# A change to a kernel

A Trainium2 kernel in raw Bass. Each change is traced through the code before it is run; then its result is given, and at the end why.

## The inputs

From the reference program:

~~~python
kernel_name = 'mk_pixart_resid_d1_seqx_r2_48d257'
~~~

The reference program's inputs, by name, type and shape:

~~~text
x: float32 [8, 512, 512]
ctx_1024: float32 [8, 512, 512]
cond_1024: float32 [8, 512]
L0_xcond_fusion_W: float32 [512, 1024]
L0_xcond_fusion_b: float32 [512]
L0_xcond_ln_gamma: float32 [512]
L0_xcond_ln_beta: float32 [512]
L0_ffn_W_fc: float32 [2048, 512]
L0_ffn_ln_w: float32 [2048]
L0_ffn_ln_b: float32 [2048]
L0_ffn_W_proj: float32 [512, 2048]
~~~

## The kernel

This version passes the check below. Parts that the changes do not touch are left out, as marked.

~~~python
from contextlib import ExitStack
import concourse.bass as bass
from concourse import mybir
F32 = mybir.dt.float32
F32R = mybir.dt.float32r
ALU = mybir.AluOpType
ACT = mybir.ActivationFunctionType
AX_X = mybir.AxisListType.X
RADD = bass.bass_isa.ReduceOp.add
NB = 8
S = 512
HID = 2048
L = 4
KC = 4
EPS = 1e-5
# ... lines 16 to 37 left out
NJ = len(JOBS)
JOB = {j: k for k, j in enumerate(JOBS)}
FIRST = [JOB[(b, 0, 0)] for b in range(NB)]
ORDER = [0, 1, None] + list(range(2, NJ))
SLOTS = range(6, len(ORDER) + 5)
TAILS = [(b, d, l) for b, dd, l in JOBS for d in ((0, 1) if l == 0 else (dd,))]
TAIL = {t: n for n, t in enumerate(TAILS)}
def place(t):
    return 2 * (t[0] % 2) + t[1]
def job(s):
    return ORDER[s] if 0 <= s < len(ORDER) else None
def tail(s):
    return None if job(s) is None or job(s) == NJ - 1 else TAIL[JOBS[job(s)]]
def tail_b(s):
    return TAIL[(JOBS[job(s)][0], 1, 0)] if job(s) is not None and JOBS[job(s)][2] == 0 else None
# ... lines 53 to 58 stand in the diff
NORM_SLOT = [("x", -1, 0), ("f", 3, 0), ("b", 3, 0), ("b", 4, 1), ("f", 3, 1)]
FEAT_SLOT = [("x", 1, 1), ("b", 5, 0), ("b", 5, 1), ("x", 1, 0), ("x", -1, 2), ("x", -1, 3), ("b", 4, 2), ("f", 3, 2),
    ("b", 4, 3), ("f", 3, 0), ("f", 3, 1), ("f", 3, 3)]
LOW_SLOT = [("f", 4, 0), ("f", 4, 1), ("b", 5, 0), ("f", 4, 3), ("b", 5, 1), ("x", 1, 1), ("x", 1, 0), ("x", -1, 2),
    ("b", 4, 2), ("x", -1, 3), ("f", 3, 2), ("b", 4, 3)]
STAT_SLOT = [("f", 3, 0), ("b", 3, 0), ("b", 4, 1), ("f", 3, 1)]
INV_SLOT = [("b", 4, 0), ("f", 4, 1), ("f", 3, 0), ("b", 4, 1)]
START_RING = [("x", 0, 0), ("x", 0, 1), ("x", 0, 2), ("x", 0, 3), ("V", 1), ("x", 1, 3), ("x", 1, 1), ("x", 1, 0),
    ("x", 1, 2), ("T", 0, 0), ("T", 0, 1), ("V", 2), ("h", 0, 3), ("T", 1, 0), ("h", 0, 1), ("h", 0, 0), ("W", 1),
    ("T", 1, 1), ("W", 2), ("h", 0, 2), ("W", 3), ("h", 1, 0), ("h", 1, 2), ("T", 3, 1), ("h", 1, 3), ("T", 2, 1),
    ("h", 1, 1), ("T", 2, 0), ("T", 3, 0), ("h", 2, 2), ("h", 2, 0), ("h", 2, 3), ("h", 3, 3), ("h", 2, 1),
    ("h", 3, 2), ("h", 3, 0), ("h", 3, 1), ("G", 0), ("T", 4, 0), ("T", 4, 1), ("h", 4, 2), ("h", 4, 1), ("h", 4, 0),
    ("T", 5, 0), ("h", 4, 3), ("T", 5, 1)]
START_NORM = [("x", 0, 0), ("x", 1, 0), ("h", 0, 1), ("h", 0, 0), ("h", 1, 0), ("h", 1, 1), ("h", 3, 1), ("h", 2, 1),
    ("h", 2, 0), ("h", 3, 0)]
# ... lines 74 to 79 left out
START_STAT = [("h", 0, 0), ("h", 0, 1), ("h", 1, 0), ("h", 1, 1), ("h", 3, 1), ("h", 2, 1), ("h", 2, 0), ("h", 3, 0)]
START_INV = [("h", 0, 0), ("h", 0, 1), ("h", 1, 0), ("h", 1, 1), ("h", 3, 1), ("h", 2, 1), ("h", 2, 0), ("h", 3, 0)]
# ... lines 82 to 85 left out
def order(first, pattern):
    out = list(first)
    for s in SLOTS:
        for who, o, n in pattern:
            if subject(who, s - o) is not None:
                out.append(("x" if who == "x" else "h", subject(who, s - o), n))
    return out
def layer(b):
    return -1 if b[0] == "x" else TAILS[b[1]][2]
SUM_SLOT = 23
ROW_SLOT = (4, 7)
USERS = []
for _u in START_RING:
    USERS += [_u + (0,), _u + (1,)] if _u[0] == "T" else [_u]
for _s in SLOTS:
    if _s == SUM_SLOT:
        USERS.append(("M",))
    if _s in ROW_SLOT:
# ... lines 104 to 109 stand in the diff
            USERS.append(("x" if _who == "x" else "h", _i, _n))
USERS += [("F", _u, _h) for _u in range(4) for _h in (0, 1)]
USERS += [("T", LAST, _n, _i) for _n in (0, 1) for _i in (0, 1)]
BANK = {u: n for n, u in enumerate(USERS)}
T1N = {u: n for n, u in enumerate(u for u in USERS if u[0] == "T")}
T2N = {u: n for n, u in enumerate(u for u in USERS if u[0] in "xh")}
NBACK = len(T2N)
NORMED = {u: n + 1 for n, u in enumerate(u for u in order(START_NORM, NORM_SLOT) if 0 <= layer(u) < 3)}
# ... lines 118 to 125 stand in the diff
    if layer(_u) < 3:
        NTOK.setdefault(_u[:2], len(NTOK))
NTOK_OF = list(NTOK)
ADDS = [sum(4 * (JOBS[j][2] > 0) for j in range(k + 1)) for k in range(NJ)]
BY_ROW = (1, 2)
FOLDED = [l for l in range(1, L) if l not in BY_ROW]
NPREP = 40
PREP0 = 16
ABS0 = 6
MADE = [2 * n if n < 8 else n + 8 for n in range(NPREP)]
def pixart_block(nc, x, wt, cond, fwt, fb, gamma, beta, fct, lnw, lnb, pjt, out):
    wfu = nc.dram_tensor("wfu_scratch", [2, 128, 8, 512], F32, kind="Internal").ap()
    wfc = nc.dram_tensor("wfc_scratch", [128, KC, 4, 512], F32, kind="Internal").ap()
# ... lines 139 to 145 stand in the diff
    def sem(name):
        return ctx.enter_context(nc.semaphore(name))
    ident = sb(ctx, "ident", [128, 128])
    nhalf = sb(ctx, "nhalf", [128, 4])
    ones = sb(ctx, "ones", [128, 1])
    condt = sb(ctx, "condt", [128, L, KC])
    gam = sb(ctx, "gam", [128, KC])
    bet = sb(ctx, "bet", [128, KC])
    asum = sb(ctx, "asum", [128, 32])
    ssum = sb(ctx, "ssum", [128, 2])
    tot = sb(ctx, "tot", [128, 2])
# ... lines 157 to 172 stand in the diff
    gb = sb(ctx, "gb", [128, KC, 2])
    rl = sb(ctx, "rl", [128, NB, 2, 4])
    RAW = []
    sb(p0, "gap", [128, 7, 512])
    for l in range(L):
        sb(p0, f"gap{l}", [128, KC, 512])
        RAW.append(sb(p0, f"RAW{l}", [128, KC, 512]))
    p0.close()
    xbuf = sb(p1, "xbuf", [128, 4, 512])
    raw0 = sb(p1, "raw0", [128, 512])
    stg2 = [sb(p1, f"stg2{i}", [128, 512]) for i in range(2)]
    WH, WL = [], []
    for l in range(L):
        WH.append(sb(p1, f"WH{l}", [128, KC, 512], F32R))
        WL.append(sb(p1, f"WL{l}", [128, KC, 512], F32R))
    AH, AL = {}, {}
    for s in (0, 1, 3, 2):
        AH[s] = sb(p1, f"AH{s}", [128, KC, S], F32R)
# ... lines 191 to 196 stand in the diff
    xbuf1 = sb(p3, "xbuf1", [128, 4, 512])
    p3.close()
    raw = [raw0, sb(p1, "raw1", [128, 512])]
    res = [sb(p1, f"res{i}", [128, 512], F32R) for i in range(3)]
    p1.close()
    xh = [sb(p2, "xh0", [128, KC, S], F32R)]
    wcol = sb(p2, "wcol", [128, NC])
    bcol = sb(p2, "bcol", [128, NC])
    wb = sb(p2, "wb", [128, NC, 4], F32R)
    nmu = sb(p2, "nmu", [128, 2, 4])
    msum = sb(p2, "msum", [128, 2, 2, 4])
    msq = sb(p2, "msq", [128, 2, 4])
    vge = sb(p2, "vge", [128, 2, 4])
    veg = sb(p2, "veg", [128, 2, 4])
    rg = sb(p2, "rg", [128, 2, 4])
# ... lines 212 to 220 left out
    hc = [sb(p2, f"hc{i}", [128, 8, 128]) for i in range(2)]
# ... lines 222 to 226 left out
    xl = [sb(p2, "xl0", [128, KC, S], F32R)]
    x1 = [sb(p2, f"x1{i}", [128, 512]) for i in range(4)]
    xh.append(sb(p2, "xh1", [128, KC, S], F32R))
    xl.append(sb(p2, "xl1", [128, KC, S], F32R))
    gh = [sb(p2, f"gh{i}", [128, S], F32R) for i in range(3)]
    gl = [sb(p2, f"gl{i}", [128, S], F32R) for i in range(3)]
    g = [sb(p2, f"g{i}", [128, S]) for i in range(2)]
    ob = [sb(p2, f"ob{i}", [128, 512]) for i in range(4)]
    acc = [sb(p2, f"acc{i}", [128, S]) for i in range(2)]
    acq = [sb(p2, f"acq{i}", [128, S]) for i in range(2)]
# ... lines 237 to 245 left out
    PS = [ctx.enter_context(nc.psum_tensor(f"ps{i}", [128, 512], F32)) for i in range(8)]
# ... lines 247 to 258 left out
    s_gp, s_fr = sem("s_gp"), sem("s_fr")
    s_bp, s_tot, s_mm, s_t1, s_t2 = sem("s_bp"), sem("s_tot"), sem("s_mm"), sem("s_t1"), sem("s_t2")
    f_fu, f_t1, f_fc, f_pj, f_st, f_cc = (
        sem(n) for n in ("f_fu", "f_t1", "f_fc", "f_pj", "f_st", "f_cc"))
    s_wh, s_y, s_t, s_nt, s_xn, s_ah, s_h, s_abs = (
        sem(n) for n in ("s_wh", "s_y", "s_t", "s_nt", "s_xn", "s_ah", "s_h", "s_abs"))
    s_ph, s_sg, s_gr, s_rc = sem("s_ph"), sem("s_sg"), sem("s_gr"), sem("s_rc")
    f_xh, f_g, f_hi, f_sq, f_ev = (sem(n) for n in ("f_xh", "f_g", "f_hi", "f_sq", "f_ev"))
    s_wd, s_nc, s_cn, s_a, s_sf, s_sc, s_bs, s_ag, s_nm = (
        sem(n) for n in ("s_wd", "s_nc", "s_cn", "s_a", "s_sf", "s_sc", "s_bs", "s_ag", "s_nm"))
    s_al, s_xs, s_xa, s_xm, s_ss, s_th = (
        sem(n) for n in ("s_al", "s_xs", "s_xa", "s_xm", "s_ss", "s_th"))
    s_fo, s_gv, s_ct = sem("s_fo"), sem("s_gv"), sem("s_ct")
    f_sh, f_sp, f_x1, f_b1, f_a1, f_n1, f_xl = (
        sem(n) for n in ("f_sh", "f_sp", "f_x1", "f_b1", "f_a1", "f_n1", "f_xl"))
    f_lo, f_s1, f_mu, f_ms, f_vg, f_v2, f_xb, f_bw, f_bl, f_cs, f_last = (
        sem(n) for n in ("f_lo", "f_s1", "f_mu", "f_ms", "f_vg", "f_v2", "f_xb", "f_bw", "f_bl", "f_cs", "f_last"))
    s_c, s_wp, s_p, s_v, s_rs, s_nb, s_xr, s_xb, s_pp, s_pl = (
        sem(n) for n in ("s_c", "s_wp", "s_p", "s_v", "s_rs", "s_nb", "s_xr", "s_xb", "s_pp", "s_pl"))
    s_w0 = sem("s_w0")
    s_gb, s_ws = sem("s_gb"), sem("s_ws")
    f_rd = sem("f_rd")
    f_ma, f_mp = sem("f_ma"), sem("f_mp")
    f_pl = sem("f_pl")
    f_cbo = sem("f_cbo")
    f_xf, f_r1, f_s2, f_r2, f_sm, f_xc, f_fin = (
        sem(n) for n in ("f_xf", "f_r1", "f_s2", "f_r2", "f_sm", "f_xc", "f_fin"))
# ... lines 286 to 291 stand in the diff
    d_res = [sem(f"d_res{i}") for i in range(3)]
    d_rw, d_row = sem("d_rw"), sem("d_row")
    d_cr, d_cc = sem("d_cr"), sem("d_cc")
    d_fu, d_fc, d_col, d_fb = sem("d_fu"), sem("d_fc"), sem("d_col"), sem("d_fb")
    d_pj = [sem(f"d_pj{i}") for i in range(4)]
    d_hc = [sem(f"d_hc{i}") for i in range(2)]
    d_xr = [sem(f"d_xr{i}") for i in range(3)]
    d_o = [sem(f"d_o{i}") for i in range(4)]
    block = ctx.enter_context(nc.Block())
    def stored(t):
        return 16 * (t[0] // 2 + 1)
    @block.tensor
    def _(e):
        def claim(n):
# ... lines 306 to 308 left out
            if u[0] == "T" and layer(u) == 3:
                e.wait_ge(s_bs, 2 * STATS[("h", u[1], u[2])] - 1 + u[3])
            elif u[0] == "T":
# ... lines 312 to 318 left out
            elif u[0] == "V":
                e.wait_ge(s_rc, BY_ROW.index(u[1]) + 1)
# ... lines 321 to 324 left out
        def shift(l):
# ... lines 326 to 328 left out
            if l in BY_ROW:
                e.wait_ge(s_rc, BY_ROW.index(l) + 1)
            else:
                e.wait_ge(s_fo, KC * FOLDED.index(l) + KC)
# ... lines 333 to 356 left out
        def mm(k, m):
            if k is None:
                return
            b, d, l = JOBS[k]
            s, i = place(JOBS[k]), 4 * k + m
# ... lines 362 to 364 left out
            for q in range(KC):
                if m == 0:
                    e.wait_ge(s_al, LOWS[("x", b, q) if l == 0 else ("h", TAIL[(b, d, l - 1)], q)])
                    if k == JOB[(0, 0, l)]:
                        if l == 0:
                            e.wait_ge(s_w0, q + 1)
                        else:
                            e.wait_ge(s_wh, 4 * l - 3 + q)
                        if (l, q) in WEIGHT_P:
                            e.wait_ge(s_wp, WEIGHT_P.index((l, q)) + 1)
                        else:
                            e.wait_ge(s_wd, WEIGHT_D.index((l, q)) + 1)
                for w, a in ((WH[l], AH[s]), (WL[l], AH[s]), (WH[l], AL[s])):
                    r = e.matmul(GATE[i % 3][:], w[:, q, m * 128:(m + 1) * 128], a[:, q, :], start=(n == 0), stop=(n == 11))
# ... lines 379 to 385 stand in the diff
            if t[2] > 0:
                e.wait_ge(s_v, ADDS[k])
            elif t[1] == 0:
                e.wait_ge(s_sf, 4 * t[0] + 4)
            else:
                e.wait_ge(s_sc, 4 * k + 4)
            for i in range(2):
                n, c = BANK[("T", tau, pr, i)], (2 * pr + i) * 128
                claim(n)
                for m in range(KC):
                    r = e.transpose(RING[n % 5][:, m * 128:(m + 1) * 128], H[s][:, m, c:c + 128], ident[:])
                r.then_inc(s_t1, 1)
        def back(what, idx, m):
            if idx is None or layer((what, idx)) == 3:
# ... lines 400 to 465 left out
        def proj(j):
# ... lines 467 to 471 left out
            if j == 0:
                e.wait_ge(f_x1, 8)
                e.wait_ge(s_bs, 2 * STATS[("h", LAST, 1)])
            for t in range(4):
                if b > 0 and c == 0:
                    e.wait_ge(f_ev, 4 * b - 3 + t)
                for a in (gh, gl):
                    r = e.matmul(PROJ[t][:], a[BUFFER[j]][:, t * 128:(t + 1) * 128], PJ[c], start=(c == 0 and a is gh),
                                 stop=(c == NC - 1 and a is gl))
            r.then_inc(f_pj, 1)
        def proj_left(t):
            for j in range(LEFT, NB * NC):
                e.wait_ge(f_hi, j + 1)
                e.wait_ge(f_lo, j + 1)
                for a in (gh, gl):
                    r = e.matmul(PROJ[t][:], a[BUFFER[j]][:, t * 128:(t + 1) * 128], PJ[j % NC], start=False,
                                 stop=(j == NB * NC - 1 and a is gl))
# ... lines 489 to 572 left out
        for s in SLOTS:
            if s in ROW_SLOT:
                add_rows(ROW_SLOT.index(s))
# ... lines 576 to 608 left out
        tokens(LAST, 0)
        tokens(LAST, 1)
# ... lines 611 to 613 left out
        for j in range(NB * NC):
# ... lines 615 to 618 left out
            if b + 1 < NB and c in FUSE_AT:
                fuse(4 * b + 4 + FUSE_AT.index(c), 0)
            if b + 1 < NB and c - 1 in FUSE_AT:
                fuse(4 * b + 4 + FUSE_AT.index(c - 1), 1)
            if b + 1 < NB and c - 3 == FUSE_AT[3]:
                feat(4 * b + 7)
            if behind(j) is not None:
                proj(behind(j))
            if b + 1 < NB and c - 3 in FUSE_AT[0:3]:
                feat(4 * b + 4 + FUSE_AT.index(c - 3))
        proj_left(0)
        moments(NB - 1)
        proj_left(1)
        proj_left(2)
        proj_left(3)
    @block.scalar
    def _(e):
        def split(l, k):
            e.wait_ge(d_w[l][k], 16)
# ... lines 638 to 643 stand in the diff
            b, d, l = JOBS[k]
            i = 4 * k + m
            c = i % 3
            bias = condt if l == 0 else cnd
            e.wait_ge(s_mm, i + 1)
            if i >= 5 and JOBS[(i - 5) // 4][2] == 0:
                e.wait_ge(s_sc, i - 5 + 1)
            if i >= 5 and JOBS[(i - 5) // 4][2] > 0:
                e.wait_ge(s_v, ADDS[(i - 5) // 4] - 3 + (i - 5) % 4)
            if i == 0:
                e.wait_ge(s_nc, 1)
            if m == 0 and l > 0 and k == JOB[(0, 0, l)]:
                e.wait_ge(s_cn, 2 * l)
            e.activation(yb[i % 5][:], GATE[c][:], ACT.Sigmoid, bias=ncnd[:, l, m:m + 1], scale=-1.0).then_inc(s_y, 1)
            e.activation(GATE[c][:], GATE[c][:], ACT.Tanh, bias=bias[:, l, m:m + 1]).then_inc(s_t, 1)
        def norm(tau, pr):
            if tau is None or layer(("h", tau)) == 3:
                return
            p, w = ("h", tau, pr), NTOK[("h", tau)]
            r = (STATS[p] - 1) % 8
            e.wait_ge(s_nb, SHIFTS[p])
            if w >= 2 and NORMED[p] < NORMED[("h", tau, 1 - pr)]:
                e.wait_ge(s_t2, max(T2N[(*NTOK_OF[w - 2], m)] for m in range(KC)) + 1)
            for i in range(2):
                e.activation(ntok[w % 2][:, 2 * pr + i, :], RING[BANK[("T", tau, pr, i)] % 5][:], ACT.Identity,
                             bias=nbp[:, r, i:i + 1], scale=rsp[:, r, i:i + 1]).then_inc(s_nt, 1)
        def norm_x(b):
            if b is None:
# ... lines 672 to 677 left out
            for i in range(4):
                if b == 0 and i % 2 == 0:
                    e.wait_ge(s_xb, i // 2 + 1)
                e.activation(ntok[w % 2][:, i, :], (xbuf1 if b == 1 else xbuf)[:, i, :], ACT.Identity, bias=nb[:, b % 2, i:i + 1],
                             scale=rs[:, b % 2, i:i + 1]).then_inc(s_xn, 1)
        def feature(what, idx, m):
            if idx is None or layer((what, idx)) == 3:
                return
            u = (what, idx, m)
            n, s = BANK[u] % 5, 2 * (idx % 2) if what == "x" else place(TAILS[idx])
            e.wait_ge(s_t2, T2N[u] + 1)
            if what == "h":
                e.activation(H[s][:, m, :], RING[n][:], ACT.Identity, bias=bet[:, m:m + 1],
# ... lines 691 to 705 left out
        def take_row(l):
            e.wait_ge(s_fr, BY_ROW.index(l) + 1)
# ... lines 708 to 712 left out
            dst = (raw0[0:2, :], xbuf1[0:2, 0, :])[h]
            e.activation(dst, RING[BANK[("G", h)] % 5][0:2, :], ACT.Copy).then_inc(s_gr, 1)
        def sign(n):
            r = MADE[n]
            e.wait_ge(s_pl, n + 1)
            e.wait_ge(d_res[r % 3], 16 * (r // 3))
            e.activation(res[r % 3][:], stg2[n % 2][:], ACT.Sign).then_inc(s_sg, 1)
        def made(s):
            if PREP0 < s <= PREP0 + 8:
                high(s - PREP0 - 1)
            if PREP0 + 8 < s <= PREP0 + NPREP:
                sign(s - PREP0 - 1)
        def sizes(s, i):
            if ABS0 <= s < ABS0 + 16:
# ... lines 727 to 733 stand in the diff
                e.wait_ge(s_mm, 4 * JOB[(7, 0, 3)] + 4)
            e.activation(hch[i][:], hc[i][:], ACT.Copy).then_inc(f_sh, 1)
        def unit_feat(u):
            b, t = u // 4, u % 4
            e.wait_ge(f_t1, u + 1)
            if b >= 2 and t == 0:
                e.wait_ge(f_fc, NC * (b - 1))
            if u == 0:
                e.wait_ge(s_xs, 4 * NB)
            if u == 4:
                e.wait_ge(d_hs[2], 64)
            e.activation(xh[b % 2][:, :, t * 128:(t + 1) * 128], TURNED[:].rearrange("p (a t) -> p a t", a=KC),
                         ACT.Copy).then_inc(f_xh, 1)
        def hidden(j):
# ... lines 748 to 753 left out
            if FORMER[j] is not None:
# ... lines 755 to 837 left out
        gates(3, 1)
        feature("h", 2, 1)
        feature("h", 3, 2)
        for s in SLOTS:
            feature("x", batch(s - 1), 1)
            feature("h", tail_b(s - 5), 0)
            feature("h", tail_b(s - 5), 1)
            gates(job(s - 2), 2)
            if s == 57:
                whole(0)
            sizes(s, 0)
            feature("x", batch(s - 1), 0)
            norm_x(batch(s + 1))
            made(s)
# ... lines 852 to 857 stand in the diff
            norm(tail_b(s - 4), 1)
            feature("x", batch(s + 1), 2)
            feature("x", batch(s + 1), 3)
            gates(job(s - 1), 0)
            feature("h", tail_b(s - 4), 2)
            norm(tail(s - 3), 1)
            gates(job(s - 1), 1)
            feature("h", tail(s - 3), 2)
            feature("h", tail_b(s - 4), 3)
            if s == 8:
                take_rows(1)
            feature("h", tail(s - 3), 0)
            feature("h", tail(s - 3), 1)
            feature("h", tail(s - 3), 3)
# ... lines 872 to 879 left out
        for j in range(NB * NC):
# ... lines 881 to 885 left out
            if b + 1 < NB and c - 3 in FUSE_AT:
                unit_feat(4 * b + 4 + FUSE_AT.index(c - 3))
            if c - 1 in FUSE_AT and 4 * b + 5 + FUSE_AT.index(c - 1) < NU:
                whole(4 * b + 5 + FUSE_AT.index(c - 1))
# ... lines 890 to 892 left out
    def _(e):
        def blend(k, m):
            if k is None:
# ... lines 896 to 899 left out
            e.scalar_tensor_tensor(GATE[c][:], yb[i % 5][:], 1.0, GATE[c][:], ALU.subtract, ALU.mult, reverse0=True).then_inc(s_p, 1)
        def scan(k, m):
            if k is None:
                return
            b, d, l = JOBS[k]
            i = 4 * k + m
            c = i % 3
            e.wait_ge(s_a, i + 1)
            e.wait_ge(s_p, i + 1)
            if l > 0:
                rv = slice(None, None, -1) if d else slice(None)
                e.tensor_tensor_scan(yb[i % 5][:, rv], ab[c][:, rv], GATE[c][:, rv], 0.0, ALU.mult, ALU.add).then_inc(s_sc, 1)
                return
            s = 2 * (b % 2)
# ... lines 914 to 925 stand in the diff
            for i in range(2):
                u = ("T", tau, pr, i)
                e.wait_ge(s_t1, T1N[u] + 1)
                e.bn_stats(bnp[:, r, i, 0:6], RING[BANK[u] % 5][:]).then_inc(s_bs, 1)
# ... lines 930 to 935 stand in the diff
            u = (what, idx, m)
            s = 2 * (idx % 2) if what == "x" else place(TAILS[idx])
            e.wait_ge(s_ah, HIGHS[u])
            e.tensor_tensor(AL[s][:, m, :], RING[BANK[u] % 5][:], AH[s][:, m, :].bitcast(F32), ALU.subtract).then_inc(s_al, 1)
        def input_stats(b):
            if b is None:
                return
            r = b % 2
            if b == 0:
                e.wait_ge(s_c, 4)
                for h in range(2):
                    for i in (2 * h, 2 * h + 1):
                        e.wait_ge(d_x0[i], 16)
                        e.bn_stats(bn[:, 0, i, 0:6], xbuf[:, i, :]).then_inc(s_xs, 1)
                    for i in (2 * h, 2 * h + 1):
                        e.wait_ge(s_xs, i + 1)
                        e.bn_aggr(mvx[:, 0, i, :], bn[:, 0, i, :]).then_inc(s_xa, 1)
                    p = slice(2 * h, 2 * h + 2)
                    e.wait_ge(s_xa, 2 * h + 2)
                    e.tensor_scalar(nm[:, 0, p], mvx[:, 0, p, 0], -1.0, None, ALU.mult).then_inc(s_xm, 1)
                return
            for i in range(4):
                if i == 0:
                    e.wait_ge(d_x1 if b == 1 else d_xb, 16 if b == 1 else 16 * (b - 1))
                e.bn_stats(bn[:, r, i, 0:6], (xbuf1 if b == 1 else xbuf)[:, i, :]).then_inc(s_xs, 1)
            for i in range(4):
                e.wait_ge(s_xs, 4 * b + i + 1)
                e.bn_aggr(mvx[:, r, i, :], bn[:, r, i, :]).then_inc(s_xa, 1)
        def fold(l):
            for q in range(KC):
# ... lines 966 to 968 left out
                if q == 0:
                    e.tensor_scalar(bw[l], RAW[l][:, q, :], bet[:, q:q + 1], None, ALU.mult).then_inc(s_fo, 1)
                    continue
                e.wait_ge(s_fo, KC * FOLDED.index(l) + q)
# ... lines 973 to 976 left out
        def low_weights(l, k):
# ... lines 978 to 984 left out
            if l in BY_ROW:
                e.wait_ge(s_fr, BY_ROW.index(l) + 1)
            else:
                e.wait_ge(s_fo, KC * FOLDED.index(l) + KC)
# ... lines 989 to 1012 left out
            e.scalar_tensor_tensor(raw[n % 2][:], raw[n % 2][:], gam[:, n % KC:n % KC + 1], fbb[:], ALU.mult,
                                   ALU.subtract).then_inc(s_ct, 1)
        def thresholds():
            e.wait_ge(s_tot, 1)
            e.tensor_scalar(th[:], RING[BANK[("M",)] % 5][:, 0:2], 1.0 / (512 * HID), 1e-6, ALU.mult, ALU.add).then_inc(s_ss, 1)
            e.wait_ge(s_ss, 3)
            e.tensor_scalar(nth[:], th[:], -0.5, None, ALU.mult).then_inc(s_th, 1)
            e.wait_ge(s_th, 1)
            e.tensor_scalar(th[:], th[:], 0.5, None, ALU.mult).then_inc(s_th, 1)
        def cut(u):
            i = u % 2
            e.wait_ge(f_sh, u + 1)
            e.tensor_tensor(hcl[i][:], hc[i][:], hch[i][:].bitcast(F32), ALU.subtract).then_inc(f_sp, 1)
        def resid(u, h):
            b, t, i, r = u // 4, u % 4, u % NX1, u % 2
# ... lines 1028 to 1034 stand in the diff
                if u == 4:
                    e.wait_ge(d_res[0], 16 * 16)
                    e.wait_ge(d_res[1], 16 * 16)
                    e.wait_ge(d_res[2], 16 * 16)
                if u >= NX1:
                    e.wait_ge(f_fin, u - NX1 + 1)
                e.scalar_tensor_tensor(x1[i][:], FUSED[u, 0][:], rl[:, b, 0, t:t + 1], xr[u % 3][:], ALU.mult,
                                       ALU.add).then_inc(f_x1, 1)
                return
            e.wait_ge(f_x1, 2 * u + 1)
            e.scalar_tensor_tensor(x1[i][:], FUSED[u, 1][:], rl[:, b, 1, t:t + 1], x1[i][:], ALU.mult,
                                   ALU.add).then_inc(f_x1, 1)
            e.wait_ge(f_x1, 2 * u + 2)
            e.bn_stats(bn[:, r, 0, 0:6], x1[i][:]).then_inc(f_b1, 1)
            e.wait_ge(f_b1, u + 1)
            e.bn_aggr(mv[:, r, 0, :], bn[:, r, 0, :]).then_inc(f_a1, 1)
        def unit_norm(u):
# ... lines 1052 to 1055 left out
            e.tensor_scalar(n1[:], x1[u % NX1][:], mv[:, r, 0, 0:1], rs[:, r, 0:1], ALU.subtract, ALU.mult).then_inc(f_n1, 1)
        def unit_lo(u):
            b, t = u // 4, u % 4
            e.wait_ge(f_xh, u + 1)
            if u == 0:
                e.wait_ge(d_hs[0], 64)
            if u == 4:
                e.wait_ge(d_hs[3], 64)
# ... lines 1064 to 1066 left out
        def low_part(j):
            c = j % NC
            e.wait_ge(f_hi, j + 1)
            if FORMER[j] is not None:
# ... lines 1071 to 1088 left out
        def columns():
            e.wait_ge(d_col, 32)
            for i, v in enumerate((wcol, bcol)):
# ... lines 1092 to 1097 left out
        def deviation(b):
# ... lines 1099 to 1102 left out
            for i, p in enumerate((TURNED, PS[2])):
# ... lines 1104 to 1108 left out
            e.tensor_scalar(veg[:, r, :], msum[:, r, 1, :], 1.0 / HID, EPS, ALU.mult, ALU.add).then_inc(f_vg, 1)
# ... lines 1110 to 1196 left out
        for s in SLOTS:
# ... lines 1198 to 1208 left out
            stats(tail(s - 3), 1)
            scan(job(s - 2), 2)
            input_stats(batch(s + 2))
            if s == ABS0 + 16:
                sums_abs()
            if s == 57:
                cut(0)
            if s == 58:
                cut(1)
            blend(job(s - 2), 3)
            low("x", batch(s + 1), 2)
            centred(s)
            scan(job(s - 2), 3)
            blend(job(s - 1), 0)
            low("h", tail_b(s - 4), 2)
# ... lines 1224 to 1229 stand in the diff
                thresholds()
            low("h", tail(s - 3), 2)
            low("h", tail_b(s - 4), 3)
            scan(job(s - 1), 1)
        resid(0, 0)
        resid(0, 1)
        cut(2)
        unit_norm(0)
        resid(1, 0)
        resid(1, 1)
        cut(3)
        unit_lo(0)
        unit_norm(1)
        resid(2, 0)
        columns()
# ... lines 1245 to 1251 left out
        stats(LAST, 0)
        unit_lo(3)
        stats(LAST, 1)
        sum_rows()
        cut(4)
        for j in range(NB * NC):
            b, c = j // NC, j % NC
            if b + 1 < NB and c - 2 in FUSE_AT:
                unit_norm(4 * b + 4 + FUSE_AT.index(c - 2))
# ... lines 1261 to 1266 left out
            if b + 1 < NB and c in FUSE_AT:
                resid(4 * b + 4 + FUSE_AT.index(c), 0)
            if b + 1 < NB and c - 1 in FUSE_AT:
                resid(4 * b + 4 + FUSE_AT.index(c - 1), 1)
            if b + 1 < NB and c - 3 in FUSE_AT[0:3]:
                unit_lo(4 * b + 4 + FUSE_AT.index(c - 3))
            if c - 1 in FUSE_AT and 4 * b + 5 + FUSE_AT.index(c - 1) < NU:
                cut(4 * b + 5 + FUSE_AT.index(c - 1))
# ... lines 1275 to 1290 left out
    def _(e):
        def minus():
            e.wait_ge(d_c, 48)
            e.tensor_scalar(ncnd[:, 0, :], condt[:, 0, :], -1.0, 1.0, ALU.mult, ALU.mult).then_inc(s_nc, 1)
        def keep(k, m):
            if k is None:
                return
            i = 4 * k + m
            c = i % 3
            e.wait_ge(s_y, i + 1)
            e.tensor_scalar(ab[c][:], yb[i % 5][:], 1.0 - 1e-8, 1e-8, ALU.min, ALU.max).then_inc(s_a, 1)
        def add(k, m):
            if k is None or JOBS[k][2] == 0:
                return
            b, d, l = JOBS[k]
            s, i = place(JOBS[k]), 4 * k + m
            e.wait_ge(s_sc, i + 1)
# ... lines 1308 to 1314 stand in the diff
            r = (STATS[p] - 1) % 8
            e.wait_ge(s_ag, 2 * STATS[p])
            if l == 3:
                e.tensor_tensor(rl[:, b, d, 2 * pr:2 * pr + 2], mvp[:, r, :, 1], nhalf[:, 0:2], ALU.pow).then_inc(s_rs, 1)
                return
            e.tensor_tensor(rsp[:, r, :], mvp[:, r, :, 1], nhalf[:, 0:2], ALU.pow).then_inc(s_rs, 1)
            e.tensor_scalar(nmp[:, r, :], mvp[:, r, :, 0], -1.0, 1.0, ALU.mult, ALU.mult).then_inc(s_nm, 1)
# ... lines 1322 to 1327 stand in the diff
            else:
                e.wait_ge(s_wh, 4 * l - 3 + k)
            if l > 0:
                if l in BY_ROW:
                    e.wait_ge(s_fr, BY_ROW.index(l) + 1)
                else:
                    e.wait_ge(s_fo, KC * FOLDED.index(l) + KC)
                e.tensor_scalar(RAW[l][:, k, :], RAW[l][:, k, :], gam[:, k:k + 1], None, ALU.mult).then_inc(s_ws, 1)
                e.wait_ge(s_ws, sum(w[0] > 0 for w in WEIGHT_P[:WEIGHT_P.index((l, k)) + 1]))
            e.tensor_tensor(WL[l][:, k, :], RAW[l][:, k, :], WH[l][:, k, :].bitcast(F32), ALU.subtract).then_inc(s_wp, 1)
        def columns_of_rows():
            e.wait_ge(d_c, 48)
            e.tensor_scalar(gb[:, :, 0], gam[:], 1.0 / 512, None, ALU.mult).then_inc(s_gb, 1)
            e.tensor_copy(gb[:, :, 1], bet[:]).then_inc(s_gb, 1)
        def inv_x(b):
            if b is None:
                return
            r = b % 2
            if b == 0:
                for h in range(2):
                    p = slice(2 * h, 2 * h + 2)
                    e.wait_ge(s_xa, 2 * h + 2)
                    e.tensor_tensor(rs[:, 0, p], mvx[:, 0, p, 1], nhalf[:, 0:2], ALU.pow).then_inc(s_xr, 1)
                    e.wait_ge(s_xm, h + 1)
                    e.wait_ge(s_xr, h + 1)
                    e.tensor_tensor(nb[:, 0, p], nm[:, 0, p], rs[:, 0, p], ALU.mult).then_inc(s_xb, 1)
                return
            e.wait_ge(s_xa, 4 * b + 4)
            e.tensor_tensor(rs[:, r, :], mvx[:, r, :, 1], nhalf[:], ALU.pow).then_inc(s_xr, 1)
            e.tensor_scalar(nm[:, r, :], mvx[:, r, :, 0], -1.0, 1.0, ALU.mult, ALU.mult).then_inc(s_xm, 1)
            e.wait_ge(s_xm, b + 2)
            e.wait_ge(s_xr, b + 2)
            e.tensor_tensor(nb[:, r, :], nm[:, r, :], rs[:, r, :], ALU.mult).then_inc(s_xb, 1)
# ... lines 1361 to 1389 left out
        def inv_1(u):
            r = u % 2
            e.wait_ge(f_a1, u + 1)
            e.tensor_tensor(rs[:, r, 0:1], mv[:, r, 0:1, 1], nhalf[:, 0:1], ALU.pow).then_inc(f_r1, 1)
# ... lines 1394 to 1405 left out
        def inv_2(b):
# ... lines 1407 to 1411 left out
            e.tensor_tensor(rg[:, r, :], vge[:, r, :], nhalf[:], ALU.pow).then_inc(f_r2, 1)
# ... lines 1413 to 1428 left out
            e.wait_ge(f_xb, u + 1)
            e.tensor_tensor(ob[u % 4][:], ob[u % 4][:], x1[u % NX1][:], ALU.add).then_inc(f_fin, 1)
        e.memset(ident[:], 0.0).then_inc(s_c, 1)
        e.wait_ge(s_c, 1)
        e.affine_select(out=ident[:], in_=ident[:], compare_op=ALU.not_equal, fill=1.0, base=0, pattern=[[-1, 128]],
                        channel_multiplier=1).then_inc(s_c, 1)
        e.memset(bn[:, :, :, 6:8], 0.0).then_inc(s_c, 1)
        e.memset(bn[:, :, :, 8], 512 * EPS).then_inc(s_c, 1)
        e.memset(bnp[:, :, :, 6:8], 0.0).then_inc(s_c, 1)
        e.memset(bnp[:, :, :, 8], 512 * EPS).then_inc(s_c, 1)
        e.memset(nhalf[:], -0.5).then_inc(s_c, 1)
        e.memset(ones[:], 1.0).then_inc(s_c, 1)
        e.wait_ge(s_c, 8)
        inv_x(0)
# ... lines 1443 to 1448 stand in the diff
        low_weights(1, 2)
        keep(0, 1)
        keep(0, 2)
        low_weights(1, 1)
        keep(0, 3)
        low_weights(1, 3)
        inv(0, 0)
        inv(0, 1)
        keep(1, 0)
        keep(1, 1)
        low_weights(2, 2)
        inv(1, 0)
        keep(1, 2)
        low_weights(2, 3)
# ... lines 1463 to 1470 left out
        inv(2, 0)
        add(2, 0)
        inv(3, 0)
        for s in SLOTS:
            inv(tail_b(s - 4), 0)
            keep(job(s - 3), 2)
            add(job(s - 3), 1)
            inv(tail(s - 4), 1)
            keep(job(s - 3), 3)
            keep(job(s - 2), 0)
            inv_x(batch(s + 1))
            add(job(s - 3), 2)
            add(job(s - 3), 3)
            keep(job(s - 2), 1)
# ... lines 1485 to 1490 stand in the diff
            inv(tail_b(s - 4), 1)
        addx(1)
        inv_1(0)
        addx(2)
        inv_1(1)
        inv_1(2)
        addx(3)
        inv_1(3)
        inv(LAST, 0)
        inv(LAST, 1)
        addx(4)
        for j in range(NB * NC):
            b, c = j // NC, j % NC
            if b > 0 and c == 2:
                inv_2(b - 1)
            squares(j)
            if j in (4, 7):
                whole_row((4, 7).index(j))
            if b + 1 < NB and c - 1 in FUSE_AT:
                inv_1(4 * b + 4 + FUSE_AT.index(c - 1))
            if c - 1 in FUSE_AT and 4 * b + 5 + FUSE_AT.index(c - 1) < NU:
                addx(4 * b + 5 + FUSE_AT.index(c - 1))
# ... lines 1513 to 1516 left out
            if b == NB - 1 and c in LAST_ADDS:
                add_c(4 * b + LAST_ADDS.index(c))
        inv_2(NB - 1)
        for u in (NU - 2, NU - 1):
            add_mean(u)
    @block.sync
    def _(e):
        def load_w(l):
            v = wt[l].rearrange("(k p) n -> p k n", p=128)
            for k in range(KC):
                e.dma_start(RAW[l][:, k, :], v[:, k, :]).then_inc(d_w[l][k], 16)
        def load_x(b):
            e.wait_ge(s_xn, 4 if b == 2 else 4 * b)
            e.dma_start(xbuf[:], x_v[b]).then_inc(d_xb, 16)
        def store(t):
# ... lines 1532 to 1538 stand in the diff
            else:
                e.wait_ge(s_gp, 1)
            e.dma_start(xbuf1[:], fwt_v[:, KC * h:KC * h + KC, :]).then_inc(d_rw, 16)
        def put_rows():
            e.wait_ge(s_gr, 2)
            e.dma_start(rows_hbm[0:1, :], raw0[0:1, :]).then_inc(d_row, 16)
            e.dma_start(rows_hbm[1:2, :], xbuf1[0:1, 0, :]).then_inc(d_row, 16)
            e.wait_ge(s_gv, 2)
            e.dma_start(rows_hbm[2:3, :], fbb[1:2, :]).then_inc(d_row, 16)
        def spread_row(i):
            if i == 0:
                e.wait_ge(d_row, 48)
            else:
                e.wait_ge(s_ct, 4 * i)
            e.dma_start(fbb[:], rows_hbm[i].partition_broadcast(128)).then_inc(d_fb, 16)
# ... lines 1554 to 1575 left out
        def spread_sums():
            e.wait_ge(f_cs, 1)
            e.dma_start(sums_hbm[:], ob[2][0:4, :]).then_inc(d_cr, 16)
            e.wait_ge(d_cr, 16)
            for i, dst in enumerate((c1, ob[0], cB, ob[1])):
                e.dma_start(dst[:], sums_hbm[i].partition_broadcast(128)).then_inc(d_cc, 16)
        def store_out(u):
            if u < NU - 4:
                e.wait_ge(f_fin, u + 1)
            else:
                e.wait_ge(f_last, u - NU + 5)
            e.dma_start(out[u // 4, (u % 4) * 128:(u % 4 + 1) * 128, :], ob[u % 4][:]).then_inc(d_o[u % 4], 16)
        def load_unit(u):
            b, q, i = u // 4, u % 4, u % 2
            if u >= 2:
# ... lines 1591 to 1597 stand in the diff
        for i in range(4):
            e.dma_start(xbuf[:, i, :], x_v[0, :, i, :]).then_inc(d_x0[i], 16)
        load_w(0)
        e.dma_start(xbuf1[:], x_v[1]).then_inc(d_x1, 16)
        e.dma_start(condt[:], cond).then_inc(d_c, 16)
        e.dma_start(gam[:], gamma).then_inc(d_c, 16)
        e.dma_start(bet[:], beta).then_inc(d_c, 16)
        load_w(1)
        load_w(2)
        load_w(3)
        e.dma_start(fbb[:], fb.partition_broadcast(128)).then_inc(d_fb, 16)
        load_abs(0)
        load_abs(1)
        load_half(0)
        load_half(1)
        for s in SLOTS:
            if batch(s + 4) is not None and batch(s + 4) > 1:
# ... lines 1615 to 1628 left out
            if job(s - 3) is not None and JOBS[job(s - 3)][2] == 3:
# ... lines 1630 to 1671 left out
        for s in range(4):
            e.wait_ge(d_hs[s], 64)
        for i in range(4):
            e.wait_ge(d_o[i], 16 * NB)
    ctx.close()
def kernel(**inputs):
# ... lines 1678 to 1682 left out
    cols = lambda v: v.reshape(-1, 128).T
    data = {
# ... lines 1685 to 1687 left out
        "fwt": a["L0_xcond_fusion_W"].T,
# ... lines 1689 to 1691 left out
        "fct": a["L0_ffn_W_fc"].T,
        "lnw": cols(a["L0_ffn_ln_w"]),
        "lnb": cols(a["L0_ffn_ln_b"]),
        "pjt": a["L0_ffn_W_proj"].T,
# ... lines 1696 to 1698 left out
    for name, v in data.items():
        v = _np.ascontiguousarray(v)
        arrays[f"in_{name}"] = v
        args.append(nc.dram_tensor(f"in_{name}", v.shape, _mybir.dt.from_np(v.dtype), kind="ExternalInput").ap())
    o = nc.dram_tensor("out_0", (NB, S, 512), _mybir.dt.float32, kind="ExternalOutput").ap()
# ... lines 1704 to 1706 left out
~~~

## The check

Each version is built for the chip and then run in the instruction-level simulator with its race detector on. The run must end, and the outputs must be finite and agree with the reference within bounds. A version can fail by a data race, a semaphore race, a deadlock, NaN or inf, wrong values, a read of memory that it has not written, or a refusal by the build. The simulator fills memory that was never written with NaN and refuses most reads of bytes that still belong to an earlier tile.

## Change 1, to the kernel above

~~~diff
--- before.py
+++ after.py
@@ -53,6 +53,11 @@
 def batch(s):
     return JOBS[job(s)][0] if job(s) is not None and JOBS[job(s)][2] == 0 else None
 LAST = len(TAILS) - 1
+LATE = [(0, 0, 3), (2, 1, 3)]
+BYDMA = [TAIL[t] for t in LATE]
+GET_SLOT = [15, 18, 21, 24, 34, 37, 40, 43]
+LATE_SLOT = [21, 24, 27, 30, 40, 43, 46, 49]
+LATE_INV = [31, 50]
 RING_SLOT = [("B", "x", -2, 3), ("B", "x", -1, 0), ("B", "x", -2, 2), ("B", "b", 3, 2), ("B", "f", 2, 2),
     ("B", "b", 3, 3), ("B", "x", -1, 1), ("B", "f", 2, 0), ("B", "f", 2, 1), ("B", "f", 2, 3), ("B", "b", 3, 0),
     ("T", "f", 1, 0), ("T", "b", 1, 0), ("B", "b", 3, 1), ("T", "b", 2, 1), ("T", "f", 1, 1)]
@@ -104,6 +109,8 @@
         USERS.append(("G", ROW_SLOT.index(_s)))
     for _what, _who, _o, _n in RING_SLOT:
         _i = subject(_who, _s - _o)
+        if _what == "T" and _i in BYDMA:
+            continue
         if _i is not None and _what == "T":
             USERS += [("T", _i, _n, 0), ("T", _i, _n, 1)]
         elif _i is not None and (_who == "x" or TAILS[_i][2] < 3):
@@ -118,8 +125,10 @@
 HIGHS = {u: n + 1 for n, u in enumerate(u for u in order(START_FEAT, FEAT_SLOT) if layer(u) < 3)}
 RESID = {u: n + 1 for n, u in enumerate(u for u in order(START_FEAT, FEAT_SLOT) if 0 <= layer(u) < 3)}
 LOWS = {u: n + 1 for n, u in enumerate(u for u in order(START_LOW, LOW_SLOT) if layer(u) < 3)}
-STATS = {u: n + 1 for n, u in enumerate(order(START_STAT, STAT_SLOT) + [("h", LAST, 0), ("h", LAST, 1)])}
-INVS = {u: n + 1 for n, u in enumerate(order(START_INV, INV_SLOT) + [("h", LAST, 0), ("h", LAST, 1)])}
+STATS = [u for u in order(START_STAT, STAT_SLOT) if u[1] not in BYDMA] + [("h", LAST, 0), ("h", LAST, 1)]
+STATS = {u: n + 1 for n, u in enumerate(STATS)}
+INVS = [u for u in order(START_INV, INV_SLOT) if u[1] not in BYDMA] + [("h", LAST, 0), ("h", LAST, 1)]
+INVS = {u: n + 1 for n, u in enumerate(INVS)}
 SHIFTS = {u: n + 1 for n, u in enumerate(u for u in INVS if layer(u) < 3)}
 NTOK = {}
 for _u in order(START_NORM, NORM_SLOT):
@@ -139,7 +148,7 @@
     rows_hbm = nc.dram_tensor("rows_scratch", [3, 512], F32, kind="Internal").ap()
     sums_hbm = nc.dram_tensor("sums_scratch", [4, 512], F32, kind="Internal").ap()
     wpj = nc.dram_tensor("wpj_scratch", [128, NC, 512], F32, kind="Internal").ap()
-    hs = nc.dram_tensor("hs_scratch", [NB, 128, 2 * KC, S], F32, kind="Internal").ap()
+    hs = nc.dram_tensor("hs_scratch", [NB, 2, 128, KC, S], F32, kind="Internal").ap()
     ctx, p0, p1, p2, p3 = ExitStack(), ExitStack(), ExitStack(), ExitStack(), ExitStack()
     def sb(stack, name, shape, dt=F32):
         return stack.enter_context(nc.sbuf_tensor(name, shape, dt))
@@ -157,16 +166,18 @@
     th = sb(ctx, "th", [128, 2])
     nth = sb(ctx, "nth", [128, 2])
     bn = sb(ctx, "bn", [128, 2, 4, 9])
-    rs = sb(ctx, "rs", [128, 4, 4])
-    nm = sb(ctx, "nm", [128, 4, 4])
-    nb = sb(ctx, "nb", [128, 4, 4])
+    rs = sb(ctx, "rs", [128, 2, 4])
+    nm = sb(ctx, "nm", [128, 2, 4])
+    nb = sb(ctx, "nb", [128, 2, 4])
     bnp = sb(ctx, "bnp", [128, 8, 2, 9])
     rsp = sb(ctx, "rsp", [128, 8, 2])
     nmp = sb(ctx, "nmp", [128, 8, 2])
     mvp = sb(ctx, "mvp", [128, 8, 2, 2])
     mvx = sb(ctx, "mvx", [128, 2, 4, 2])
     nbp = sb(ctx, "nbp", [128, 8, 2])
-    mv = sb(ctx, "mv", [128, 2, 4, 2])
+    bnd = sb(ctx, "bnd", [128, 2, 9])
+    mvd = sb(ctx, "mvd", [128, 4, 2])
+    mv = sb(ctx, "mv", [128, 2, 1, 2])
     cnd = sb(ctx, "cnd", [128, L, KC])
     ncnd = sb(ctx, "ncnd", [128, L, KC])
     fbb = sb(ctx, "fbb", [128, 512])
@@ -191,6 +202,7 @@
         AL[s] = sb(p1, f"AL{s}", [128, KC, S], F32R)
     H = [sb(p1, f"H{s}", [128, KC, S]) for s in range(4)]
     ntok = [sb(p1, f"ntok{i}", [128, 4, 512]) for i in range(2)]
+    tokd = [sb(p1, f"tokd{i}", [128, 512]) for i in range(2)]
     bw = [None, stg2[0][:], stg2[1][:], raw0[:]]
     yb = [sb(p1, f"yb{i}", [128, S]) for i in range(5)]
     ab = [sb(p1, f"ab{i}", [128, S]) for i in range(3)]
@@ -286,6 +298,8 @@
     d_x0 = [sem(f"d_x0{i}") for i in range(4)]
     d_w = [[sem(f"d_w{l}{k}") for k in range(KC)] for l in range(L)]
     d_c, d_x1, d_xb = sem("d_c"), sem("d_x1"), sem("d_xb")
+    d_td = [sem(f"d_td{i}") for i in range(2)]
+    s_lm, s_lb, s_la, s_lr = sem("s_lm"), sem("s_lb"), sem("s_la"), sem("s_lr")
     d_ab = [sem(f"d_ab{i}") for i in range(2)]
     d_hs = [sem(f"d_hs{s}") for s in range(4)]
     d_raw = [sem(f"d_raw{i}") for i in range(2)]
@@ -379,7 +393,7 @@
                     n += 1
             r.then_inc(s_mm, 1)
         def tokens(tau, pr):
-            if tau is None:
+            if tau is None or tau in BYDMA:
                 return
             t = TAILS[tau]
             s, k = place(t), JOB[(t[0], 0, 0)] if t[2] == 0 else JOB[t]
@@ -638,6 +652,14 @@
             if l == 1 and k == 0:
                 e.wait_ge(d_c, 48)
             e.activation(WH[l][:, k, :], RAW[l][:, k, :], ACT.Copy, scale=gam[:, k:k + 1]).then_inc(s_wh, 1)
+        def get(n):
+            b, d, l = LATE[n // 4]
+            i, s = n % 4, place(LATE[n // 4])
+            e.wait_ge(d_hs[s], stored(LATE[n // 4]))
+            if n >= 2:
+                e.wait_ge(s_lb, n - 1)
+            v = hs[b, d, :, :, i * 128:(i + 1) * 128].rearrange("p k t -> t (p k)")
+            e.dma_start(tokd[n % 2][:], v, allow_slow_non_contiguous=True).then_inc(d_td[n % 2], 16)
         def gates(k, m):
             if k is None:
                 return
@@ -727,7 +749,7 @@
                 absolute(2 * (s - ABS0) + i)
         def whole(u):
             i = u % 2
-            e.wait_ge(d_hc[i], 16 * (u // 2) + 16)
+            e.wait_ge(d_hc[i], 32 * (u // 2) + 32)
             if u >= 2:
                 e.wait_ge(f_fu, 2 * u - 2)
             if u == 0:
@@ -852,6 +874,8 @@
             sizes(s, 1)
             norm(tail(s - 3), 0)
             gates(job(s - 2), 3)
+            if s in GET_SLOT:
+                get(GET_SLOT.index(s))
             if s == 6:
                 take_rows(0)
             norm(tail_b(s - 3), 0)
@@ -914,12 +938,14 @@
             if b >= 2 and m == 0:
                 e.wait_ge(d_hs[s], stored((b - 2, 0, 3)))
                 e.wait_ge(d_hs[s + 1], stored((b - 2, 1, 3)))
-                e.wait_ge(s_t1, max(T1N[("T", TAIL[(b - 2, i, 3)], p, 1)] for i in (0, 1) for p in (0, 1)) + 1)
+                v = [T1N[("T", TAIL[(b - 2, i, 3)], p, 1)] for i in (0, 1) for p in (0, 1) if (b - 2, i, 3) not in LATE]
+                if v:
+                    e.wait_ge(s_t1, max(v) + 1)
             e.tensor_tensor_scan(H[s][:, m, :], ab[c][:], GATE[c][:], 0.0, ALU.mult, ALU.add).then_inc(s_sf, 1)
             e.tensor_tensor_scan(H[s + 1][:, m, :][:, ::-1], ab[c][:, ::-1], GATE[c][:, ::-1], 0.0, ALU.mult,
                                  ALU.add).then_inc(s_sc, 1)
         def stats(tau, pr):
-            if tau is None:
+            if tau is None or tau in BYDMA:
                 return
             n = STATS[("h", tau, pr)] - 1
             r = n % 8
@@ -930,6 +956,18 @@
             for i in range(2):
                 e.wait_ge(s_bs, 2 * n + i + 1)
                 e.bn_aggr(mvp[:, r, i, :], bnp[:, r, i, :]).then_inc(s_ag, 1)
+        def late(n):
+            i = n % 4
+            e.wait_ge(d_td[n % 2], 16 * (n // 2) + 16)
+            if n == 0:
+                e.wait_ge(s_lm, 2)
+            if n >= 2:
+                e.wait_ge(s_la, n - 1)
+            e.bn_stats(bnd[:, n % 2, 0:6], tokd[n % 2][:]).then_inc(s_lb, 1)
+            e.wait_ge(s_lb, n + 1)
+            if n >= 4:
+                e.wait_ge(s_lr, n // 4)
+            e.bn_aggr(mvd[:, i, :], bnd[:, n % 2, :]).then_inc(s_la, 1)
         def low(what, idx, m):
             if idx is None or layer((what, idx)) == 3:
                 return
@@ -1028,7 +1066,11 @@
             e.wait_ge(f_fu, 2 * u + h + 1)
             if h == 0:
                 if t == 0:
-                    e.wait_ge(s_rs, max(INVS[("h", TAIL[(b, d, 3)], p)] for d in (0, 1) for p in (0, 1)))
+                    for d in range(2):
+                        if (b, d, 3) in LATE:
+                            e.wait_ge(s_lr, LATE.index((b, d, 3)) + 1)
+                        else:
+                            e.wait_ge(s_rs, max(INVS[("h", TAIL[(b, d, 3)], p)] for p in (0, 1)))
                 e.wait_ge(f_xf, u + 1)
                 if u == 0:
                     e.wait_ge(d_hs[1], 64)
@@ -1224,6 +1266,8 @@
             scan(job(s - 1), 0)
             low("x", batch(s + 1), 3)
             blend(job(s - 1), 1)
+            if s in LATE_SLOT:
+                late(LATE_SLOT.index(s))
             if s == 8:
                 bias_rows(1)
             if s == 24:
@@ -1308,7 +1352,7 @@
             e.wait_ge(s_h, RESID[("h", TAIL[(b, d, l - 1)], m)])
             e.tensor_tensor(H[s][:, m, :], H[s][:, m, :], yb[i % 5][:], ALU.add).then_inc(s_v, 1)
         def inv(tau, pr):
-            if tau is None:
+            if tau is None or tau in BYDMA:
                 return
             p = ("h", tau, pr)
             b, d, l = TAILS[tau]
@@ -1322,6 +1366,12 @@
             e.wait_ge(s_nm, SHIFTS[p])
             e.wait_ge(s_rs, INVS[p])
             e.tensor_tensor(nbp[:, r, :], nmp[:, r, :], rsp[:, r, :], ALU.mult).then_inc(s_nb, 1)
+        def late_inv(n):
+            b, d, l = LATE[n]
+            if n == 0:
+                e.wait_ge(s_lm, 2)
+            e.wait_ge(s_la, 4 * n + 4)
+            e.tensor_tensor(rl[:, b, d, :], mvd[:, :, 1], nhalf[:], ALU.pow).then_inc(s_lr, 1)
         def low_weights(l, k):
             if l == 0:
                 e.wait_ge(s_w0, k + 1)
@@ -1443,6 +1493,8 @@
         low_weights(0, 3)
         minus()
         columns_of_rows()
+        e.memset(bnd[:, :, 6:8], 0.0).then_inc(s_lm, 1)
+        e.memset(bnd[:, :, 8], 512 * EPS).then_inc(s_lm, 1)
         low_weights(0, 2)
         inv_x(1)
         keep(0, 0)
@@ -1485,6 +1537,8 @@
             remains(s - 1)
             pieces(s - 1)
             add(job(s - 2), 0)
+            if s in LATE_INV:
+                late_inv(LATE_INV.index(s))
             inv(tail(s - 3), 0)
             if s == 58:
                 addx(0)
@@ -1532,7 +1586,7 @@
             b, d, l = t
             s = place(t)
             e.wait_ge(s_v, ADDS[JOB[t]])
-            e.dma_start(hs[b, :, KC * d:KC * d + KC, :], H[s][:]).then_inc(d_hs[s], 16)
+            e.dma_start(hs[b, d], H[s][:]).then_inc(d_hs[s], 16)
         def load_half(h):
             if h == 0:
                 e.wait_ge(s_xn, 8)
@@ -1591,7 +1645,8 @@
                 e.wait_ge(f_sp, u - 1)
             if u == 0:
                 e.wait_ge(s_mm, 4 * JOB[(6, 1, 3)] + 4)
-            e.dma_start(hc[i][:], hs[b, :, :, q * 128:(q + 1) * 128]).then_inc(d_hc[i], 16)
+            for d in range(2):
+                e.dma_start(hc[i][:, KC * d:KC * d + KC, :], hs[b, d, :, :, q * 128:(q + 1) * 128]).then_inc(d_hc[i], 16)
             if u >= 3:
                 e.wait_ge(f_x1, 2 * u - 5)
             e.dma_start(xr[u % 3][:], x[b, q * 128:(q + 1) * 128, :]).then_inc(d_xr[u % 3], 16)
~~~

### Trace

1. The diff, in order.
- `LATE`, `BYDMA`, `GET_SLOT`, `LATE_SLOT`, `LATE_INV`: tails (0,0,3) and (2,1,3) get a separate path.
- `USERS` drops their "T" entries. `STATS` and `INVS` drop them too; `SHIFTS` is derived from `INVS`.
- DRAM `hs` becomes [NB, 2, 128, KC, S].
- `rs`, `nm`, `nb` and `mv` shrink; `bnd`, `mvd` and `tokd[2]` are new.
- New semaphores: `d_td[2]`, `s_lm`, `s_lb`, `s_la`, `s_lr`.
- `tokens`, `stats` and `inv` skip `BYDMA`.
- ACT gains `get`, a DMA from `hs` to `tokd`; `whole` now waits 32 per unit on `d_hc`.
- `scan` drops the `s_t1` wait for late tails.
- DVE gains `late`; `resid` splits its wait between `s_lr` and `s_rs`.
- Pool gains `late_inv` and two memsets of `bnd`.
- SP's store writes `hs[b, d]`; `load_unit` issues two DMAs into `hc`.

2. Numbering. Does dropping users skew the banks? `BANK`, `T1N` and `T2N` are enumerated from the filtered `USERS`, and `tokens` skips the same tails. `STATS` and `INVS` are filtered by the same `BYDMA`. The start lists name tails 0 to 3, all of layer 0, so none is late. The printed counts stay consistent.

3. Layout of `get`. The source `hs[b, d, :, :, i*128:(i+1)*128]` has shape [128, 4, 128] with strides 2048, 512, 1. Under "p k t -> t (p k)", p and k merge into stride 512, count 512, giving [128, 512] as `tokd` has. The feature order is permuted, but mean and variance over 512 values do not depend on order. There are 65536 single-element runs; with 128 partitions outermost 16 engines share them, 4096 each plus the completion descriptor. The Trainium skill's DMA page sets the HWDGE limit at 65,535 per engine, so this fits. ACT may issue such a DMA.

4. Source bytes. (0,0,3) has place 0, and `d_hs[0]` is awaited at 16. (2,1,3) has place 1, and `d_hs[1]` is awaited at 32. Both are full completion counts of the store to `hs[b, d]`. The H slot is overwritten only after `scan` has waited for those stores, and the late tails no longer read H through the PE, so dropping their `s_t1` term leaves no reader uncovered.

5. Statistics operands. `bnd[:, :, 6:8]` and `bnd[:, :, 8]` are written by Pool with `s_lm` reaching 2, and `late(0)` waits for 2. Columns 0:6 come from `bn_stats`, and `bn_aggr` waits `s_lb >= n+1`. Rewriting `bnd[n % 2]` waits `s_la >= n-1`, the aggregation of n-2. `mvd` is reused at n = 4 after `s_lr >= 1`. `late_inv(0)` waits `s_la >= 4` and `late_inv(1)` waits 8. `resid` awaits `s_lr` at 1 for b=0 and 2 for b=2. These close.

6. `hc`. Two loads give 32 per unit; `whole(u)` waits 32, 32, 64, 64 for u = 0..3. The refill for u waits `f_sp >= u-1`, which is `cut(u-2)`, itself after `whole(u-2)`. No two units mix on one semaphore. The shrunk `rs`, `nm`, `nb` and `mv` are indexed by r in 0..1, and `mv` only at its third index 0. The SBUF total cannot be formed from the printed lines; `tokd` adds 4096 bytes per partition to p1.

7. Progress of the `get`/`late` handshake. `get(n)` for n >= 2 has `e.wait_ge(s_lb, n - 1)`.
- `get(0)` is at slot 15 and `get(1)` at 18, neither with an `s_lb` wait.
- `get(2)` is at slot 21 and needs `s_lb >= 1`, incremented by `bn_stats` of `late(0)`.
- `LATE_SLOT[0]` is also 21.
Does DVE reach `late(0)` in slot 21 while ACT stands in slot 21 at `get(2)`?

8. ACT order in slot 21: `gates(job(19), 2)`, ..., `gates(job(19), 3)`, then `get(2)`, and only later `gates(job(20), 0)` and `gates(job(20), 1)`. ORDER[i] is i-1 from index 3, so job(19) = 18 and job(20) = 19. Before `get(2)`, ACT has issued sigmoids through i = 4*18+3 = 75, so `s_y` can be at most 76.

9. DVE order in slot 21: `scan(job(s - 1), 0)`, `low("x", ...)`, `blend(job(s - 1), 1)`, then `late(0)`. The scan has k = 19, m = 0, i = 76, and waits `e.wait_ge(s_a, i + 1)` = 77. The increments of `s_a` come from Pool's `keep`, whose call for i = 76 first has `e.wait_ge(s_y, i + 1)` = 77. Only the sigmoid of `gates(19, 0)` brings `s_y` to 77, and ACT issues it after `get(2)`.

10. The cycle: ACT waits for `s_lb >= 1`; DVE must pass a scan needing `s_a >= 77`; Pool needs `s_y >= 77`; ACT must pass `get(2)`. Could an earlier `s_lb` increment break it? `late` holds the only one and its first call is in slot 21. Could the ACT wait be passed over? It stands in the ACT instruction stream before the gates. The hidden lines of `blend` are not needed, as the scan before `late` already closes the loop. Every edge is a printed line, and no timing changes it.

11. Remaining trips: `get(3)` at slot 24 against `late(1)` at 24 has the same shape, as do `get(6)` at 40 against `late(4)` at 40 (needs `s_lb >= 5`) and `get(7)` at 43. `get(4)` at 34 needs `s_lb >= 3`, given by `late(2)` at slot 27, and is harmless.

12. Weighing. Data, layout and semaphore counts hold in the printed lines; the space total is an open point ahead of the run. The wait cycle in slot 21 is certain on every schedule and comes before any output. The forecast is a deadlock with ACT at `get(2)`, DVE at the scan of i = 76 and Pool held on `s_y`.

Verdict before the run: it deadlocks (chance of passing: 3 in 100).

### Result

The version deadlocked.

~~~text
DeadlockException: Deadlock detected!
simulate(): machine quiescent with 7 timeline(s) still parked — deadlock:
  Core 0: DVE waits for ACT, ACT waits for DVE.
  Core 0: DVE is stuck at I-14257 (TensorScalarPtr, kernel.py:924): s_t (Sem115) is 76 and must be >= 77. ACT I-10548 (Activation, kernel.py:680) would add 1, but comes 6 instructions after I-10540, where ACT is stuck; 147 more instructions would add to it.
  Core 0: ACT is stuck at I-10540 (DMACopy, kernel.py:662): s_lb (Sem217) is 0 and must be >= 1. DVE I-14265 (BNStats, kernel.py:966) would add 1, but comes 5 instructions after I-14257, where DVE is stuck; 7 more instructions would add to it.
  Core 0: SP is stuck at I-20358 (DMACopy, kernel.py:1613): s_pl (Sem175) is 4 and must be >= 5. PL I-18202 (TensorTensor, kernel.py:1427) would add 1, but comes 7 instructions after I-18191, where PL is stuck; 35 more instructions would add to it.
  Core 0: PE is stuck at I-2153 (EventSemaphore, just before kernel.py:422): s_nt (Sem116) is 66 and must be >= 70. ACT I-10543 (Activation, kernel.py:690) would add 1, but comes 2 instructions after I-10540, where ACT is stuck; 125 more instructions would add to it.
  Core 0: PL is stuck at I-18191 (TensorScalarPtr, kernel.py:1345): s_y (Sem114) is 76 and must be >= 77. ACT I-10547 (Activation, kernel.py:679) would add 1, but comes 5 instructions after I-10540, where ACT is stuck; 147 more instructions would add to it.
~~~

## Trying a fix

Steps 7 to 11 found this fault. The message shows ACT at `get(2)` with `s_lb` 0 of 1, Pool at `s_y` 76 of 77. DVE stops at `s_t` 76 of 77, in `blend(job(s - 1), 0)`, just before step 9's scan. A repair can put each `late(n)` in a slot before `get(n + 2)`; the `LATE_SLOT` line supplies that for all four trips.

~~~diff
--- before.py
+++ after.py
@@ -57,5 +57,5 @@
 BYDMA = [TAIL[t] for t in LATE]
 GET_SLOT = [15, 18, 21, 24, 34, 37, 40, 43]
-LATE_SLOT = [21, 24, 27, 30, 40, 43, 46, 49]
+LATE_SLOT = [20, 23, 26, 29, 39, 42, 45, 48]
 LATE_INV = [31, 50]
 RING_SLOT = [("B", "x", -2, 3), ("B", "x", -1, 0), ("B", "x", -2, 2), ("B", "b", 3, 2), ("B", "f", 2, 2),
~~~

DVE had already finished slot 20 while ACT stood at `get(2)`, so `late(0)` there raises `s_lb` to 1. Slots 23, 39 and 42 likewise precede the gets at 24, 40 and 43. Every `late` still follows its own `get`, and `late_inv` at 31 and 50 still follows its four aggregations. Counts and space stay unchanged. What remains is a second fault the deadlock hid, in left-out store order or reuse of the `tokd` bytes. Chance of passing: 84 in 100.

The patched version passed the check.

The run confirms that `get` and `late` now complete on schedule in the simulator; it was not run on a chip. The patch cures the fault: `late(0)`, `late(1)`, `late(4)` and `late(5)` each stand one slot before the get that needs them. It gives up one slot of distance between each `get` and its `late`. The eight moves were run together, and none was tested alone. Those to 26, 29, 45 and 48 break no cycle, since no later get stood in the old slots of those calls.

## Why change 1 failed

The deciding rule comes from the code and the message: a wait blocks everything behind it on its queue. Before the change, ACT had no `get` and so no wait on `s_lb` ahead of the gates on which DVE depends. A chip would hang too; the Trainium skill's page on hangs lists unsatisfiable semaphore waits as a cause.

The trace in hindsight. The forecast was right, and steps 7 to 10 decided it.

Step 12 is false in "DVE at the scan of i = 76": DVE stopped earlier, at the blend of i = 76. The printed call `blend(job(s - 1), 0)` precedes `scan(job(s - 1), 0)`, and step 9's list of DVE calls begins after it. The scan would have been blocked as well, so the cycle stands. Pool's wait is as traced.

Step 2 is false in "The start lists name tails 0 to 3" if it means all the printed start lists: `START_RING` also names tails 4 and 5. Its "T" entries are not filtered by `BYDMA`, so a late tail there would have been counted in `T1N` and skipped by `tokens`. Which tails 4 and 5 are rests on the left-out `JOBS` lines; the patched version, which keeps these entries, passed.

Step 11's later pairs recount correctly: `get(6)` needs 5 from `late(4)`, both in slot 40. The failing run never reached them; the patched version separates them. The space total left open in step 6 is settled, since the program was built and simulated.

To carry over. When a semaphore handshake between two in-order engine queues is added inside a slotted pipeline, compare the slots of waiter and producer. Above all if the producer's slot is the same or later, check whether the producer's engine must first pass work that depends, directly or through other engines, on what the waiter's engine issues only after the new wait.
